# A change to a kernel

A Trainium2 kernel in Tile. Each change is traced through the code before it is run; then its result is given, and at the end why.

## The inputs

The reference program's inputs, by name, type and shape:

~~~text
x: float32 [4, 56, 56, 256]
L0_conv_wq: float32 [256, 256]
L0_conv_bq: float32 [256]
L0_conv_wk: float32 [256, 256]
L0_conv_bk: float32 [256]
L0_conv_wv: float32 [256, 256]
L0_conv_bv: float32 [256]
L0_conv_wo: float32 [256, 256]
L0_conv_bo: float32 [256]
L1_conv_global_feat: float32 [8, 256]
L1_conv_pos: float32 [8, 1024, 3]
L1_conv_W_adj: float32 [256, 256]
L1_conv_W_aff: float32 [256, 256]
L1_conv_b_aff: float32 [256]
L1_conv_ln_gamma: float32 [256]
L1_conv_ln_beta: float32 [256]
L2_conv_w_qkv: float32 [256, 768]
L2_conv_b_qkv: float32 [768]
L2_conv_w_proj: float32 [256, 256]
L2_conv_b_proj: float32 [256]
L2_conv_rpb0: float32 [4, 13, 13]
L2_conv_rpb1: float32 [4, 13, 13]
L3_conv_qkv_weight: float32 [768, 256]
L3_conv_qkv_bias: float32 [768]
L3_conv_proj_weight: float32 [256, 256]
L3_conv_proj_bias: float32 [256]
L3_conv_rel_bias_table: float32 [169, 8]
L3_conv_rel_index: int32 [2401]
~~~

## The kernel

This version passes the check below. Parts that the changes do not touch are left out, as marked.

~~~python
from contextlib import ExitStack, contextmanager
import numpy as np
import concourse.bass as bass
import concourse.tile as tile
from concourse import mybir
from concourse._compat import with_exitstack
from concourse.masks import make_identity
FP = mybir.dt.float32
I32 = mybir.dt.int32
AF = mybir.ActivationFunctionType
ALU = mybir.AluOpType
AX = mybir.AxisListType
PSUM = bass.MemoryType.PSUM
NIMG = 4
S = 56
T = S * S
C = 256
P = 128
CC = C // P
HD = 32
NH = 8
SCALE = HD ** -0.5
NCH = 7
CH = T // NCH
QT = 112
NT = T // QT
PAD = S + 6
KP = 2 * PAD
G2 = S // 2
WN = 49
WC = 8 * WN
# ... lines 32 to 34 left out
NEG = -1e30
SUM_MAX = 1e15
TR, TC = 8, 14
NTC = S // TC
# ... lines 39 to 48 left out
QT2 = TR2 * TC
WC2 = TR2 * S
NSB = S // (2 * TR2)
# ... lines 52 to 83 left out
    ok = (dr >= 0) & (dr <= 6) & (dc >= 0) & (dc <= 6)
# ... lines 85 to 89 left out
    for a, b, i, j, r0, nr, c0, n, rows, first, at in types:
# ... lines 91 to 109 left out
    pr, pc = np.divmod(np.arange(QT), G2)
# ... lines 111 to 115 left out
    m3 = np.full((98, 4, 98), NEG, f)
# ... lines 117 to 130 left out
def fused_blocks(ctx: ExitStack, tc: tile.TileContext, d: dict, watch=None):
    nc = tc.nc
    out = d["out"]
    const = ctx.enter_context(tc.tile_pool(name="const", bufs=1))
    psum = None
    @contextmanager
    def psum_banks():
        nonlocal psum
        with tc.tile_pool(name="psum", bufs=2, space=PSUM, reuse_waits="tile") as psum:
            yield
        psum = None
    dram = ctx.enter_context(tc.tile_pool(name="dram", bufs=1, space=bass.MemoryType.DRAM))
    def ps_s():
        return psum.tile([P, 2, 512], FP, tag="s", name="ps_s")
    def ps_t():
        return psum.tile([P, 512], FP, tag="t", name="ps_t")
    def ps_m():
        return psum.tile([P, 512], FP, tag="m", name="ps_m")
    xT = const.tile([P, CC, T], FP, name="xT")
# ... lines 150 to 161 left out
    wqkv3, wp3 = weight("wqkv3", 3 * C), weight("wp3", C)
    vec = const.tile([P, 10, CC], FP, name="vec")
    nc.scalar.dma_start(out=vec, in_=d["vec"])
    bk0, bo0, bk2, bp2, bk3, bp3, adj = (vec[:, i, :] for i in range(7))
    qbias = const.tile([P, 3, CC], FP, name="qbias")
    nc.vector.tensor_scalar_mul(qbias, vec[:, 7:10, :], SCALE)
    bc = const.tile([P, 6, C], FP, name="bc")
    nc.scalar.dma_start(out=bc, in_=d["bc"].rearrange("(o n) c -> o n c", o=1).to_broadcast([P, 6, C]))
    bv0, bv2, bv3, baff, gamma, beta = (bc[:, i, :] for i in range(6))
    if not watch:
        real = const.tile([KP, 3], FP, name="real")
        nc.scalar.dma_start(out=real, in_=d["c_real"])
        bv0p = const.tile([KP, 3, C], FP, name="bv0p")
        for i in range(3):
            nc.vector.tensor_scalar_mul(bv0p[:, i, :], bv0[:KP], real[:, i:i + 1])
    ident = const.tile([P, P], FP, name="ident")
    make_identity(nc, ident)
    ndiag = const.tile([QT, QT], FP, name="ndiag")
    nc.vector.tensor_scalar_mul(ndiag, ident[:QT, :QT], NEG)
    ones = const.tile([P, P], FP, name="ones")
    nc.vector.memset(ones, 1.0)
    mhalf = const.tile([P, CC], FP, name="mhalf")
    nc.vector.memset(mhalf, -0.5)
    group = const.tile([P, P], FP, name="group")
    nc.scalar.dma_start(out=group, in_=d["c_group"])
    if not watch:
        m0 = const.tile([QT, 1, 8 * PAD], FP, name="m0")
        nc.scalar.dma_start(out=m0[:, 0, :], in_=d["c_m0"])
    if not watch:
        m1 = const.tile([QT, 4, 8, S], FP, name="m1")
        m1e = const.tile([QT, 4, 12, S], FP, name="m1e")
# ... lines 193 to 199 stand in the diff
            width = src.shape[2]
            flip = sp.tile([QT, QT], FP, tag=f"flip{n}", name="flip")
            nc.scalar.dma_start(out=flip, in_=d[f"c_flip{n}"])
            mk = sp.tile([QT, mask.shape[1]], FP, tag="mk", name="mk", bufs=2)
            nc.scalar.dma_start(out=mk, in_=mask)
            for h in range(4):
                hank = sp.tile([QT, nk, n], FP, tag="hank", name="hank", bufs=4)
                for qr in range(rows_q):
                    nc.sync.dma_start(
                        out=hank[qr * n:(qr + 1) * n],
                        in_=bass.AP(src.tensor, src[h, first - qr, 0].offset, [[1, n], [width, nk], [1, n]]))
                step = 512 // n
                for k in range(0, nk, step):
                    kk = min(step, nk - k)
                    pm = ps_m()
                    nc.tensor.matmul(pm[:QT, :kk * n], lhsT=flip, rhs=hank[:, k:k + kk, :],
                                     start=True, stop=True)
                    mv = mk.rearrange("p (k c) -> p k c", c=n)
                    mv = mv.to_broadcast([QT, kk, n]) if mv.shape[1] == 1 else mv[:, k:k + kk, :]
                    nc.vector.tensor_tensor(dst[:, h, k:k + kk, :],
                                            pm[:QT, :kk * n].rearrange("p (k c) -> p k c", c=n), mv, ALU.add)
        if not watch:
# ... lines 222 to 227 left out
        idx = sp.tile([P, WN * WN], I32, name="idx")
        nc.scalar.dma_start(out=idx, in_=d["relidx"].to_broadcast([P, WN * WN]))
        idxf = sp.tile([P, WN, WN], FP, name="idxf")
        nc.vector.tensor_copy(idxf.rearrange("p a b -> p (a b)"), idx)
        row = sp.tile([P, 2], I32, name="row")
        nc.gpsimd.iota(row, pattern=[[P, 2]], base=0, channel_multiplier=1)
        rowf = sp.tile([P, 2], FP, name="rowf")
        nc.vector.tensor_copy(rowf, row)
        hot = sp.tile([P, 2, WN, 98], FP, name="hot")
        tab = sp.tile([P, 2, NH], FP, name="tab")
        nc.scalar.dma_start(out=tab[:, 0], in_=d["table"][:P])
        nc.scalar.dma_start(out=tab[:NR - P, 1], in_=d["table"][P:])
# ... lines 240 to 246 stand in the diff
            for a, n in ((0, P), (1, NR - P)):
                nc.tensor.matmul(pb[:98, k * NH:(k + 1) * NH], lhsT=hot[:n, a, k, :], rhs=tab[:n, a, :],
                                 start=(a == 0), stop=(a == 1))
        base = sp.tile([98, NH, WN], FP, name="base")
# ... lines 251 to 261 stand in the diff
        gst = pool.tile([P, CC, 2], FP, name="gn_gst")
        dv = pool.tile([P, CC], FP, name="gn_dv")
        for h in range(CC):
            for c in range(NCH):
                nc.vector.bn_stats(out=st[:, h, c, :], in_=xT[:, h, c * CH:(c + 1) * CH])
            nc.vector.bn_aggr(out=mv[:, h, :], in_=st[:, h].rearrange("p a b -> p (a b)"))
        pm = ps_m()
        nc.tensor.matmul(pm[:, :CC], lhsT=group, rhs=mv[:, :, 0], start=True, stop=True)
        nc.vector.tensor_copy(gst[:, :, 0], pm[:, :CC])
        nc.vector.tensor_tensor(dv, mv[:, :, 0], gst[:, :, 0], ALU.subtract)
        nc.vector.tensor_tensor(dv, dv, dv, ALU.mult)
        nc.vector.tensor_tensor(dv, dv, mv[:, :, 1], ALU.add)
        pv = ps_m()
        nc.tensor.matmul(pv[:, :CC], lhsT=group, rhs=dv, start=True, stop=True)
# ... lines 276 to 282 stand in the diff
    def project(w, col, rhs, n):
        pm = ps_m()
        for h in range(CC):
            nc.tensor.matmul(pm[:, :n], lhsT=w[:, h, col:col + P], rhs=rhs(h),
                             start=(h == 0), stop=(h == CC - 1))
        return pm[:, :n]
    def evac(i, dst, src):
        if i % 2:
            nc.vector.tensor_copy(dst, src)
        else:
            nc.scalar.copy(dst, src)
    def attend(pool, width, head, units, po, sums):
        q, k, mask, v = units
        nk = mask.shape[2]
        s = ps_s()
        for j in range(2):
            nc.tensor.matmul(s[:QT, j, :nk], lhsT=q(head + j), rhs=k(head + j), start=True, stop=True)
        lg = pool.tile([QT, 2, width], FP, tag="lg", name="lg", bufs=3)
        lv = lg[:, :, :nk]
        nc.vector.tensor_tensor(lv, s[:QT, :, :nk], mask, ALU.add)
        nm = pool.tile([QT, 2], FP, tag="nm", name="nm", bufs=4)
        nc.vector.tensor_reduce(nm, lv, AX.X, ALU.max, negate=True)
        for j in range(2):
            nc.scalar.activation(lv[:, j], lv[:, j], AF.Exp, bias=nm[:, j:j + 1], scale=1.0,
                                 accum_out=sums[:, head + j:head + j + 1])
# ... lines 308 to 321 left out
    def finish_tile(pool, po, sums, n, store):
        rs = pool.tile([P, NH], FP, tag="rs", name="rs", bufs=2)
# ... lines 324 to 333 left out
    def out_project(w, bias, attn, g, half=None):
# ... lines 335 to 340 left out
    def layer0():
        with tc.tile_pool(name="l0", bufs=1) as big, tc.tile_pool(name="l0w", bufs=2) as pool, psum_banks():
            gst = group_stats(big)
            kT = big.tile([P, CC, PAD, PAD], FP, name="kT0")
# ... lines 345 to 351 left out
                xn = pool.tile([P, CC, 8, PAD], FP, tag="xn", name="xn0")
# ... lines 353 to 372 left out
            for g in range(NCH):
                xn = pool.tile([P, CC, 8 * PAD], FP, tag="xn", name="xnq0")
                qT = pool.tile([P, CC, CH], FP, tag="q", name="q0")
                attn = pool.tile([P, CC, CH], FP, tag="attn", name="attn0")
# ... lines 377 to 395 left out
    def attend_quads(pool, units):
        def logits(w):
            nk, nq, nu = w["nk"], w["nq"], len(w["pieces"])
            w["first"]()
            w["e"] = []
            s = [psum.tile([P, 2, 512], FP, tag=f"s{a}", name="ps_sq", bufs=1) for a in range(2)]
            for u, (k, q, *_) in enumerate(w["pieces"]):
                for j in range(4):
                    nc.tensor.matmul(s[j // 2][:nk, j % 2, u * nq:(u + 1) * nq], lhsT=k(j), rhs=q(j),
                                     start=True, stop=True)
            for a in range(2):
                e = pool.tile([P, 2, w["width"]], FP, tag=f"e{a}", name=f"e{a}", bufs=2)
                ev, sv = e[:nk, :, :nu * nq], s[a][:nk, :, :nu * nq]
                if a == 0:
                    nc.vector.tensor_tensor(ev, sv, w["mask"].to_broadcast([nk, 2, nu * nq]), ALU.add)
                    nc.scalar.activation(ev, ev, AF.Exp)
                else:
                    nc.scalar.activation(ev, sv, AF.Exp)
                    nc.gpsimd.tensor_tensor(ev, ev, w["emask"].to_broadcast([nk, 2, nu * nq]), ALU.mult)
                w["e"].append(e)
        def products(w):
            nk, nq = w["nk"], w["nq"]
            for k in range(2):
                for u, (_, _, v, start, stop) in enumerate(w["pieces"]):
                    po = w["o"](k, u)
                    for j in range(4):
                        nc.tensor.matmul(
                            po[j * HD:(j + 1) * HD], lhsT=ones[:nk, :HD] if k else v(j),
                            rhs=w["e"][j // 2][:nk, j % 2, u * nq:(u + 1) * nq], start=start, stop=stop)
            w["done"]()
        held = None
        for w in units:
            logits(w)
            w["fill"]()
            if held:
                products(held)
            held = w
        products(held)
    def spread(units, steps):
        n = len(units)
        for i, w in enumerate(units):
            mine = steps[i * len(steps) // n:(i + 1) * len(steps) // n]
# ... lines 438 to 443 stand in the diff
        with tc.tile_pool(name="l0", bufs=1) as big, tc.tile_pool(name="l0w", bufs=2) as pool, psum_banks():
            gst = group_stats(big)
            m0t = big.tile([P, 2, width], FP, name="m0t")
            for a in range(2):
                nc.sync.dma_start(out=m0t[:, a, :], in_=d["c_m0t"][a])
            outside = big.tile([P, 9, QT], FP, name="outside")
            nc.sync.dma_start(out=outside, in_=d["c_outside"].rearrange("(o n) q -> o n q", o=1).to_broadcast([P, 9, QT]))
            kE = big.tile([P, CC, 2, S, 17], FP, name="kE0")
            kI = big.tile([P, CC, 2, S, 20], FP, name="kI0")
            vd = dram.tile([T, C], FP, name="vd0")
            q, attns = {}, {}
            def project_rows(g):
                xn = pool.tile([P, CC, CH], FP, tag="xn", name="xn0")
                for h in range(CC):
                    normalise(xn[:, h, :], xT[:, h, g * CH:(g + 1) * CH], gst, h)
                qT = q[g] = pool.tile([P, CC, CH], FP, tag="q", name="q0", bufs=3)
                v = pool.tile([QT, 4, C], FP, tag="v", name="v0", bufs=1)
                def values(a):
                    pm = ps_m()
                    for j in range(2):
                        k = 2 * a + j
                        for h in range(CC):
                            nc.tensor.matmul(pm[:QT, j * C:(j + 1) * C], lhsT=xn[:, h, k * QT:(k + 1) * QT],
                                             rhs=wv0[:, h, :], start=(h == 0), stop=(h == CC - 1))
                    nc.vector.tensor_tensor(
                        v[:, 2 * a:2 * a + 2, :], pm[:QT, :].rearrange("p (j c) -> p j c", c=C),
                        bv0[:QT].rearrange("p (o c) -> p o c", o=1).to_broadcast([QT, 2, C]), ALU.add)
                    if a == 1:
                        nc.sync.dma_start(out=vd[g * CH:(g + 1) * CH, :].rearrange("(k p) c -> p k c", p=QT), in_=v)
                def keys(m):
                    pm = project(wk0, m * P, lambda h: xn[:, h, :], CH)
                    rows = pm.rearrange("p (r c) -> p r c", c=S)
                    for i in range(NTC):
                        c0, n = key_range(i, TC)
                        dst = (kE if i in (0, NTC - 1) else kI)[:, m, i // 2, TR * g:TR * (g + 1), :]
                        nc.scalar.activation(dst, rows[:, :, c0:c0 + n], AF.Identity, bias=bk0[:, m:m + 1])
                def queries(m):
                    pm = project(wq0, m * P, lambda h: xn[:, h, :], CH)
                    nc.scalar.activation(
                        qT[:, m, :].rearrange("p (t r c) -> p t r c", t=NTC, c=TC),
                        pm.rearrange("p (r t c) -> p t r c", t=NTC, c=TC),
                        AF.Identity, bias=qbias[:, 0, m:m + 1], scale=SCALE)
                return [lambda f=f, m=m: f(m) for f in (values, keys, queries) for m in range(2)]
            def quads(g, t):
                ty = (tile_type(g, NCH), tile_type(t, NTC))
                (r0, nr), (c0, n) = key_range(g, TR), key_range(t, TC)
                _, _, _, _, _, _, rows, first, at = by_type[ty]
                nk, nu = rows * n, len(first)
                kk = (kE if t in (0, NTC - 1) else kI)[:, :, t // 2].rearrange("p q r c -> p q (r c)")
                box = {}
                def gather():
                    box["v"] = pool.tile([P, 3, C], FP, tag="vp", name="vp0", bufs=3)
                    for u, k0 in enumerate(first):
                        src = vd[(r0 + k0) * S:, :]
                        nc.sync.dma_start(out=box["v"][:nk, u, :], in_=bass.AP(
                            src.tensor, vd[(r0 + k0) * S + c0, 0].offset, [[S * C, rows], [C, n], [1, C]]))
                def output(hq, k):
                    if hq + k == 0:
                        box["o"] = psum.tile([P, 512], FP, tag="o", name="ps_o")
                    return box["o"][:, (2 * hq + k) * QT:(2 * hq + k + 1) * QT]
                def finish():
                    pv = box["o"][:, :4 * QT].rearrange("p (q k c) -> p q k c", q=CC, c=QT)
                    rs = pool.tile([P, CC, QT], FP, tag="rs", name="rs0")
                    if ty == (1, 1):
                        nc.vector.reciprocal(rs, pv[:, :, 1, :])
                    else:
                        nc.vector.tensor_tensor(
# ... lines 511 to 517 stand in the diff
                        rs.rearrange("p q (r c) -> p q r c", c=TC), ALU.mult)
                def quad(hq):
                    def piece(u):
                        k0 = (r0 + first[u]) * n
                        return (lambda j: kk[j * HD:(j + 1) * HD, hq, k0:k0 + nk],
                                lambda j: q[g][j * HD:(j + 1) * HD, hq, t * QT:(t + 1) * QT],
                                lambda j: box["v"][:nk, u, (4 * hq + j) * HD:(4 * hq + j + 1) * HD],
                                u == 0, u == nu - 1)
                    return dict(
                        pieces=[piece(u) for u in range(nu)], nk=nk, nq=QT, width=3 * QT,
                        mask=m0t[:nk, 0:1, at:at + nu * QT], emask=m0t[:nk, 1:2, at:at + nu * QT],
                        o=lambda k, u: output(hq, k) if u == 0 else box["o"][:, (2 * hq + k) * QT:(2 * hq + k + 1) * QT],
                        first=no_step, done=no_step)
                a, b = quad(0), quad(1)
                a["first"], b["done"] = gather, finish
                return [a, b]
            def stream():
                for g in range(NCH):
                    steps = project_rows(g + 2) if g + 2 < NCH else [no_step] * 2
                    if g:
                        steps[2:2] = [lambda m=m: out_project(wo0, bo0, attns[g - 1], g - 1, m) for m in range(CC)]
                    attns[g] = pool.tile([P, CC, CH], FP, tag="attn", name="attn0")
                    yield from spread([w for t in range(NTC) for w in quads(g, t)], steps)
            for g in range(2):
                for step in project_rows(g):
                    step()
            attend_quads(pool, stream())
            out_project(wo0, bo0, attns[NCH - 1], NCH - 1)
    def layer1():
        with tc.tile_pool(name="l1", bufs=1) as big, tc.tile_pool(name="l1w", bufs=2) as pool, psum_banks():
            gst = group_stats(big)
# ... lines 549 to 617 left out
                mv = pool.tile([QT, 2], FP, tag="mv", name="mv1")
# ... lines 619 to 635 left out
        with tc.tile_pool(name="l2", bufs=1) as big, tc.tile_pool(name="l2w", bufs=2) as pool, psum_banks():
# ... lines 637 to 648 left out
                xn = pool.tile([P, CC, 10 * S], FP, tag="xn", name="xn2")
# ... lines 650 to 690 left out
                xn = pool.tile([P, CC, 10 * S], FP, tag="xn", name="xnq2")
                q1 = pool.tile([P, CH], FP, tag="q1", name="q1")
                q2 = pool.tile([P, 2, 2, 4, G2], FP, tag="q2", name="q2")
                attn = pool.tile([P, CC, CH], FP, tag="attn", name="attn2")
# ... lines 695 to 750 left out
    def layer2_direct():
        (types1, w1), (types2, w2) = window_types(S), window_types(G2)
        with tc.tile_pool(name="l2", bufs=1) as big, tc.tile_pool(name="l2w", bufs=2) as pool, psum_banks():
# ... lines 754 to 763 left out
            def project_rows(c):
                xn = pool.tile([P, CC, WC2], FP, tag="xn", name="xn2")
# ... lines 766 to 771 left out
                def values(a):
                    pm = ps_m()
                    for j in range(2):
                        k = 2 * a + j
                        for h in range(CC):
                            nc.tensor.matmul(pm[:QT2, j * C:(j + 1) * C], lhsT=xn[:, h, k * QT2:(k + 1) * QT2],
                                             rhs=wqkv2[:, h, 2 * C:], start=(h == 0), stop=(h == CC - 1))
                    nc.vector.tensor_tensor(
                        v[:, 2 * a:2 * a + 2, :], pm[:QT2, :].rearrange("p (j c) -> p j c", c=C),
                        bv2[:QT2].rearrange("p (o c) -> p o c", o=1).to_broadcast([QT2, 2, C]), ALU.add)
                    if a == 1:
                        nc.sync.dma_start(out=vd[c * WC2:(c + 1) * WC2, :].rearrange("(k p) c -> p k c", p=QT2), in_=v)
                def keys(m):
                    pm = project(wqkv2, C + m * P, lambda h: xn[:, h, :], WC2)
                    rows = pm.rearrange("p (r c) -> p r c", c=S)
                    act = lambda o, i: nc.scalar.activation(o, i, AF.Identity, bias=bk2[:, m:m + 1])
                    if m == 0:
                        for i in range(NTC):
                            c0, n = window_range(i, TC, S)
                            dst = (kE if i in (0, NTC - 1) else kI)[:, i // 2]
                            act(dst[:, TR2 * c:TR2 * (c + 1), :], rows[:, :, c0:c0 + n])
                    else:
                        for a in range(2):
                            r = (a - TR2 * c) % 2
                            i0 = (TR2 * c + r) // 2
                            i1 = i0 + (TR2 - r + 1) // 2
                            for t in range(2):
                                src = rows[:, r::2, 22 * t:22 * t + 34].rearrange("p i (j b) -> p b i j", b=2)
                                act(k2[:, a, t, :, i0:i1, :], src)
                def queries(m):
                    pm = project(wqkv2, m * P, lambda h: xn[:, h, :], WC2)
                    nc.scalar.activation(qc[:, m, :], pm, AF.Identity, bias=qbias[:, 1, m:m + 1], scale=SCALE)
                return [lambda f=f, m=m: f(m) for f in (values, keys, queries) for m in range(2)]
            def quads(g, i):
                box = {}
                grids = lambda a: a.rearrange("p (i a j b) -> p a b i j", a=2, b=2, j=G2)
                def quad(m):
# ... lines 809 to 814 left out
                    _, _, _, _, rows, first, at = types[tile_type(y, n // TR2), tile_type(t, n // TC)]
                    (r0, _), (c0, nc_) = window_range(y, TR2, n), window_range(t, TC, n)
                    at += at0
                    nk, nu = rows * nc_, len(first)
                    if m == 0:
# ... lines 820 to 822 left out
                        v0, sr, sc = (r0 * S + c0) * C, S * C, C
                    else:
                        kk = k2[:, a, t, b].rearrange("p r c -> p (r c)")
                        qq = grids(q[g][:, 1, :])[:, a, b, :, t * TC:(t + 1) * TC]
                        v0, sr, sc = ((2 * r0 + a) * S + 2 * c0 + b) * C + P, 2 * S * C, 2 * C
                    def gather():
                        box[m] = pool.tile([P, 3, P], FP, tag="vp", name="vp2", bufs=3)
                        for u, k0 in enumerate(first):
                            src = vd[:, :]
                            nc.sync.dma_start(out=box[m][:nk, u, :], in_=bass.AP(
                                src.tensor, src.offset + v0 + k0 * sr, [[sr, rows], [sc, nc_], [1, P]]))
                    def output(k, u):
                        if m + k + u == 0:
                            box["o"] = psum.tile([P, 512], FP, tag="o", name="ps_o")
                        return box["o"][:, (2 * m + k) * QT2:(2 * m + k + 1) * QT2]
                    def piece(u):
                        k0 = (r0 + first[u]) * nc_
                        return (lambda j: kk[j * HD:(j + 1) * HD, k0:k0 + nk],
                                lambda j: qq[j * HD:(j + 1) * HD],
                                lambda j: box[m][:nk, u, j * HD:(j + 1) * HD], u == 0, u == nu - 1)
                    return dict(
                        pieces=[piece(u) for u in range(nu)], nk=nk, nq=QT2, width=3 * QT2,
                        mask=bias[:nk, 0:2, at:at + nu * QT2], emask=bias[:nk, 2:4, at:at + nu * QT2],
                        o=output, first=gather, done=finish if m else no_step)
                def finish():
# ... lines 848 to 855 stand in the diff
                                :, i // NTC, :, i % NTC * TC:(i % NTC + 1) * TC]),
                            (1, grids(attns[g][:, 1, :])[:, a, b, :, t * TC:(t + 1) * TC])):
                        nc.vector.tensor_tensor(
                            dst, pv[:, m, 0, :].rearrange("p (r c) -> p r c", c=TC),
                            rs[:, m, :].rearrange("p (r c) -> p r c", c=TC), ALU.mult)
                return [quad(0), quad(1)]
            def project_out(g):
                def step(m, y):
                    sl = slice(y * WC2, (y + 1) * WC2)
                    pm = project(wp2, m * P, lambda h: attns[g][:, h, sl], WC2)
                    xs = xT[:, m, (2 * g + y) * WC2:(2 * g + y + 1) * WC2]
                    nc.vector.scalar_tensor_tensor(xs, pm, bp2[:, m:m + 1], xs, ALU.add, ALU.add)
                return [lambda m=m, y=y: step(m, y) for y in range(2) for m in range(CC)]
            def stream():
                for g in range(NSB):
                    steps = [f for c in (2 * g + 3, 2 * g + 4) if c < 2 * NSB for f in project_rows(c)]
                    if g:
                        steps = [no_step] * (not steps) + steps
                        steps[1:1] = project_out(g - 1)
                    attns[g] = pool.tile([P, CC, 2 * WC2], FP, tag="attn", name="attn2")
                    yield from spread([w for i in range(8) for w in quads(g, i)], steps)
            for c in range(3):
                for step in project_rows(c):
                    step()
            attend_quads(pool, stream())
            for step in project_out(NSB - 1):
                step()
    def layer3(store_rows):
        with tc.tile_pool(name="l3", bufs=1) as big, tc.tile_pool(name="l3w", bufs=2) as pool, psum_banks():
            gst = group_stats(big)
            for wr in range(8):
                rows = [(0, 7, 7 * wr + 3)] if wr < 7 else [(0, 4, S - 4), (4, 3, 0)]
                def pieces(win, h):
                    for i0, n, r0 in rows:
                        img = xT[:, h, r0 * S:(r0 + n) * S].rearrange("p (r c) -> p r c", c=S)
# ... lines 891 to 894 left out
                xn = pool.tile([P, CC, WC], FP, tag="xn", name="xn3")
# ... lines 896 to 898 left out
                qT = pool.tile([P, CC, WC], FP, tag="q", name="q3")
                kT = pool.tile([P, CC, WC], FP, tag="k", name="k3")
# ... lines 901 to 918 left out
                ty = 2 * (wr == 7)
                for head in range(0, NH, 2):
# ... lines 921 to 929 left out
                    mk = m3[:, :, head:head + 2, :]
# ... lines 931 to 933 left out
                    nc.vector.tensor_tensor(lg[:, :, 3, :], sv[:, :, 3, :], mk[:, ty + 1], ALU.add)
                    mx = pool.tile([98, 2, 4, 1], FP, tag="mx", name="mx3")
                    nc.vector.tensor_reduce(mx.rearrange("p j w o -> p j (w o)"), lg, AX.X, ALU.max)
                    nc.gpsimd.tensor_tensor(lg, lg, mx.to_broadcast([98, 2, 4, 98]), ALU.subtract)
                    nc.scalar.activation(lg, lg, AF.Exp)
                    nc.vector.tensor_reduce(sums[:, :, head:head + 2].rearrange("p w j -> p j w"), lg, AX.X, ALU.add)
                    for j in range(2):
# ... lines 941 to 944 left out
                        at = pool.tile([98, WC], FP, tag="at", name="at3", bufs=3)
                        evac(j, at, pt[:98, :WC])
                        for p in range(4):
                            nc.tensor.matmul(po[p // 2][:98, (p % 2) * C + h * HD:(p % 2) * C + (h + 1) * HD],
                                             lhsT=at[:, p * 98:(p + 1) * 98], rhs=v[:, p, h * HD:(h + 1) * HD],
                                             start=True, stop=True)
                attn = pool.tile([P, CC, WC], FP, tag="attn", name="attn3")
                for p in range(4):
                    finish_tile(pool, po[p // 2][:98, (p % 2) * C:(p % 2 + 1) * C], sums[:, p, :], 98,
                                lambda h, src: evac(h, attn[:, h, p * 98:(p + 1) * 98], src))
                for m in range(CC):
                    pm = project(wp3, m * P, lambda h: attn[:, h, :], WC)
                    pr = pool.tile([P, WC], FP, tag="pr", name="pr3")
                    nc.scalar.activation(pr, pm, AF.Identity, bias=bp3[:, m:m + 1])
                    for w, x in pieces(pr.rearrange("p (w i j) -> p w i j", i=7, j=7), m):
# ... lines 960 to 965 stand in the diff
                              in_=xT[:, :, r0 * S:(r0 + n) * S])
            if b + 1 < NIMG:
                load_rows(b + 1, r0, n)
        if watch:
# ... lines 970 to 992 stand in the diff
    qr, qc = np.divmod(np.arange(QT2), TC)
    for i, j, (r0, _), (c0, nc_), rows, first, at in types.values():
        y, x = TR2 * i + qr, TC * j + qc
        y0, x0 = np.clip(y - 3, 0, n - 7), np.clip(x - 3, 0, n - 7)
        kr, kc = np.divmod(np.arange(rows * nc_), nc_)
        for u, k0 in enumerate(first):
            ky, kx = (r0 + k0 + kr)[:, None], (c0 + kc)[:, None]
            ok = (ky >= y0) & (ky <= y0 + 6) & (kx >= x0) & (kx <= x0 + 6)
            if u:
                ok &= (k0 + kr >= first[u - 1] + rows)[:, None]
            a, b = np.nonzero(ok)
            m[a, :, at + u * QT2 + b] = rpb[:, (ky - y)[a, b] + 6, (kx - x)[a, b] + 6].T
    return m
def _arrays(i):
# ... lines 1007 to 1009 left out
    g["x"] = f(np.asarray(i["x"]).reshape(NIMG, T, C).transpose(0, 2, 1))
# ... lines 1011 to 1015 left out
    g["wqkv3"] = f(np.asarray(i["L3_conv_qkv_weight"]).T)
    g["wp3"] = f(np.asarray(i["L3_conv_proj_weight"]).T)
# ... lines 1018 to 1024 left out
        g[f"rpb{k}"] = f(np.pad(np.asarray(i[f"L2_conv_rpb{k}"]), ((0, 0), (0, 0), (n - 7, n - 7))))
    g["bias2"] = f(np.concatenate([_bias2(np.asarray(i[f"L2_conv_rpb{k}"]), n) for k, n in ((0, S), (1, G2))], axis=2))
    g["table"] = f(i["L3_conv_rel_bias_table"])
    g["relidx"] = f(np.asarray(i["L3_conv_rel_index"]).reshape(1, WN * WN))
    g.update(_constants())
    return g
def _build(arrays):
    import concourse.bacc as bacc
    nc = bacc.Bacc("TRN2", target_bir_lowering=False, num_devices=1)
    d = {n: nc.dram_tensor("in_" + n, a.shape, mybir.dt.from_np(a.dtype), kind="ExternalInput").ap()
         for n, a in arrays.items()}
    d["out"] = nc.dram_tensor("out_x", (NIMG, C, T), FP, kind="ExternalOutput").ap()
    with tile.TileContext(nc) as tc:
# ... lines 1038 to 1044 stand in the diff
                unsafe(tc, wp, watch, flag)
            again = nc.values_load(flag)
            with tc.If(again > 0):
                fused_blocks(tc, d)
    return nc
def kernel(**inputs):
    from concourse.bass_utils import run_bass_kernel_spmd
    arrays = _arrays(inputs)
    nc = _build(arrays)
    r = run_bass_kernel_spmd(nc, [{"in_" + n: a for n, a in arrays.items()}], core_ids=[0])
    y = np.asarray(r.results[0]["out_x"])
    return np.ascontiguousarray(y.transpose(0, 2, 1)).reshape(NIMG, S, S, C)
~~~

## The check

Each version is built for the chip and then run in the instruction-level simulator with its race detector on. The run must end, and the outputs must be finite and agree with the reference within bounds. A version can fail by a data race, a semaphore race, a deadlock, NaN or inf, wrong values, a read of memory that it has not written, or a refusal by the build. The simulator fills memory that was never written with NaN and refuses most reads of bytes that still belong to an earlier tile. Tile gives a tile its slot at its first write; tiles of one tag take their slots in the order in which the code first writes them, while other ready work may be reordered; a deadlock over slots is found when the kernel is built.

## Change 1, to the kernel above

~~~diff
--- before.py
+++ after.py
@@ -193,7 +193,10 @@
         m2 = const.tile([QT, 4, 10, G2], FP, name="m2")
         m2first = const.tile([QT, 4, 7, G2], FP, name="m2first")
         m2last = const.tile([QT, 4, 7, G2], FP, name="m2last")
-    m3 = const.tile([98, 4, NH, 98], FP, name="m3")
+    if watch:
+        m3d = dram.tile([98, 2, NH, 4, 98], FP, name="m3d")
+    else:
+        m3 = const.tile([98, 4, NH, 98], FP, name="m3")
     with tc.tile_pool(name="setup", bufs=1) as sp, psum_banks():
         def toeplitz(dst, src, n, rows_q, first, mask):
             nk = dst.shape[2]
@@ -240,7 +243,7 @@
         for a, n in ((0, P), (1, NR - P)):
             for w in range(2):
                 nc.vector.tensor_scalar(
-                    hot[:n, a, :, w * WN:(w + 1) * WN], idxf[:n].rearrange("p q k -> p k q"),
+                    hot[:n, a, :, w * WN:(w + 1) * WN], idxf[:n] if watch else idxf[:n].rearrange("p q k -> p k q"),
                     rowf[:n, a:a + 1], None, ALU.is_equal)
         pb = ps_m()
         for k in range(WN):
@@ -251,11 +254,20 @@
         nc.vector.tensor_copy(base, pb[:98, :WN * NH].rearrange("p (k h) -> p h k", h=NH))
         t3 = sp.tile([98, 4, 98], FP, name="t3")
         nc.scalar.dma_start(out=t3, in_=d["c_m3"])
+        if watch:
+            m3 = sp.tile([98, 2, NH, 4, 98], FP, name="m3t")
         for ty in range(4):
             for w in range(2):
                 sl = slice(w * WN, (w + 1) * WN)
-                nc.vector.tensor_tensor(
-                    m3[:, ty, :, sl], base, t3[:, ty:ty + 1, sl].to_broadcast([98, NH, WN]), ALU.add)
+                for pair in ([3] if ty % 2 else range(3)) if watch else [None]:
+                    nc.vector.tensor_tensor(
+                        m3[:, ty // 2, :, pair, sl] if watch else m3[:, ty, :, sl],
+                        base, t3[:, ty:ty + 1, sl].to_broadcast([98, NH, WN]), ALU.add)
+        if watch:
+            for a in range(2):
+                mv = m3[:, a].rearrange("p (q j) w k -> p q j (w k)", j=4)[:, :, 2:4]
+                nc.scalar.activation(mv, mv, AF.Exp)
+            nc.sync.dma_start(out=m3d, in_=m3)
     def group_stats(pool):
         st = pool.tile([P, CC, NCH, 6], FP, name="gn_st")
         mv = pool.tile([P, CC, 2], FP, name="gn_mv")
@@ -276,7 +288,8 @@
         nc.vector.tensor_scalar_add(dv, pv[:, :CC], GN_EPS)
         nc.gpsimd.tensor_tensor(gst[:, :, 1], dv, mhalf, ALU.pow)
         if watch:
-            nc.gpsimd.tensor_tensor(watch[1], watch[1], gst, ALU.add)
+            w = watch[1].rearrange("p (h a) -> p h a", h=CC)
+            nc.gpsimd.tensor_tensor(w, w, gst, ALU.add)
         return gst
     def normalise(dst, src, gst, h):
         nc.vector.tensor_scalar(dst, src, gst[:, h, 0:1], gst[:, h, 1:2], ALU.subtract, ALU.mult)
@@ -438,6 +451,9 @@
             w["fill"] = lambda mine=mine: [f() for f in mine]
             yield w
     no_step = lambda: None
+    def seen(rs):
+        w = watch[0][:, :rs.shape[1]]
+        nc.gpsimd.tensor_tensor(w, w, rs, ALU.add)
     def layer0_direct():
         *types, width = tile_types()
         by_type = {(a, b): rest for a, b, *rest in types}
@@ -511,7 +527,7 @@
                             rs, pv[:, :, 1, :],
                             outside[:, 3 * ty[0] + ty[1]:3 * ty[0] + ty[1] + 1, :].to_broadcast([P, CC, QT]), ALU.add)
                         nc.vector.reciprocal(rs, rs)
-                    nc.gpsimd.tensor_tensor(watch[0], watch[0], rs, ALU.add)
+                    seen(rs.rearrange("p q c -> p (q c)"))
                     nc.vector.tensor_tensor(
                         attns[g].rearrange("p q (r t c) -> p q t r c", t=NTC, c=TC)[:, :, t],
                         pv[:, :, 0, :].rearrange("p q (r c) -> p q r c", c=TC),
@@ -848,8 +864,7 @@
                     pv = box["o"][:, :4 * QT2].rearrange("p (q k c) -> p q k c", q=CC, c=QT2)
                     rs = pool.tile([P, CC, QT2], FP, tag="rs", name="rs2")
                     nc.vector.reciprocal(rs, pv[:, :, 1, :])
-                    w = watch[0][:, :, :QT2]
-                    nc.gpsimd.tensor_tensor(w, w, rs, ALU.add)
+                    seen(rs.rearrange("p q c -> p (q c)"))
                     (a, b), t = divmod(i // 2, 2), i % 2
                     for m, dst in (
                             (0, attns[g][:, 0, :].rearrange("p (y r c) -> p y r c", y=2, c=S)[
@@ -960,6 +975,94 @@
                         nc.gpsimd.tensor_tensor(x, x, w, ALU.add)
                 for _, n, r0 in rows:
                     store_rows(r0, n)
+    def layer3_direct(b, store_rows):
+        with tc.tile_pool(name="l3", bufs=1) as big, tc.tile_pool(name="l3w", bufs=2) as pool, psum_banks():
+            gst = group_stats(big)
+            m3 = big.tile([98, 2, NH, 4 * 98], FP, name="m3l")
+            nc.sync.dma_start(out=m3, in_=m3d.rearrange("p a h w k -> p a h (w k)"))
+            qkv, attns = {}, {}
+            def image_rows(wr):
+                return [(0, 7, 7 * wr + 3)] if wr < 7 else [(0, 4, S - 4), (4, 3, 0)]
+            def parts(wr, win, h):
+                win = win.rearrange("p (w i j) -> p w i j", i=7, j=7)
+                for i0, n, r0 in image_rows(wr):
+                    img = xT[:, h, r0 * S:(r0 + n) * S].rearrange("p (r c) -> p r c", c=S)
+                    yield (win[:, 0:7, i0:i0 + n, :].rearrange("p w i j -> p i w j"),
+                           img[:, :, 3:52].rearrange("p r (w j) -> p r w j", j=7))
+                    yield win[:, 7, i0:i0 + n, 0:4], img[:, :, 52:56]
+                    yield win[:, 7, i0:i0 + n, 4:7], img[:, :, 0:3]
+            def project_rows(wr):
+                xn = pool.tile([P, CC, WC], FP, tag="xn", name="xn3")
+                for h in range(CC):
+                    for w, x in parts(wr, xn[:, h, :], h):
+                        normalise(w, x, gst, h)
+                qT = pool.tile([P, CC, WC], FP, tag="q", name="q3")
+                kT = pool.tile([P, CC, WC], FP, tag="k", name="k3")
+                v = pool.tile([98, 4, C], FP, tag="v", name="v3")
+                qkv[wr] = qT, kT, v
+                def keys(m):
+                    pm = project(wqkv3, C + m * P, lambda h: xn[:, h, :], WC)
+                    nc.scalar.activation(kT[:, m, :], pm, AF.Identity, bias=bk3[:, m:m + 1])
+                def queries(m):
+                    pm = project(wqkv3, m * P, lambda h: xn[:, h, :], WC)
+                    nc.scalar.activation(qT[:, m, :], pm, AF.Identity, bias=qbias[:, 2, m:m + 1], scale=SCALE)
+                def values(a):
+                    pm = ps_m()
+                    for j in range(2):
+                        p = 2 * a + j
+                        for h in range(CC):
+                            nc.tensor.matmul(pm[:98, j * C:(j + 1) * C], lhsT=xn[:, h, p * 98:(p + 1) * 98],
+                                             rhs=wqkv3[:, h, 2 * C:], start=(h == 0), stop=(h == CC - 1))
+                    nc.vector.tensor_tensor(
+                        v[:, 2 * a:2 * a + 2, :], pm[:98, :].rearrange("p (j c) -> p j c", c=C),
+                        bv3[:98].rearrange("p (o c) -> p o c", o=1).to_broadcast([98, 2, C]), ALU.add)
+                return [lambda f=f, m=m: f(m) for m in range(2) for f in (keys, queries, values)]
+            def quad(wr, hq):
+                qT, kT, v = qkv[wr]
+                box = {}
+                def output(k, u):
+                    if k + u == 0:
+                        box["o"] = psum.tile([P, 2, 512], FP, tag="o", name="ps_o", bufs=1)
+                    return box["o"][:, k, u * 98:(u + 1) * 98]
+                def finish():
+                    rs = pool.tile([P, WC], FP, tag="rs", name="rs3")
+                    nc.vector.reciprocal(rs, box["o"][:, 1, :WC])
+                    seen(rs)
+                    i = (b * 8 + wr) * 2 + hq
+                    nc.vector.scalar_tensor_tensor(attns[wr][:, hq, :], box["o"][:, 0, :WC], 1.0, rs, ALU.mult, ALU.mult,
+                                                   accum_out=watch[2][:, i:i + 1])
+                def piece(u):
+                    sl = slice(u * 98, (u + 1) * 98)
+                    hr = lambda j: slice(j * HD, (j + 1) * HD)
+                    return (lambda j: kT[hr(j), hq, sl], lambda j: qT[hr(j), hq, sl],
+                            lambda j: v[:, u, (4 * hq + j) * HD:(4 * hq + j + 1) * HD], True, True)
+                mk = m3[:, wr // 7, 4 * hq:4 * hq + 4, :]
+                return dict(pieces=[piece(u) for u in range(4)], nk=98, nq=98, width=WC, mask=mk[:, 0:2, :],
+                            emask=mk[:, 2:4, :], o=output, first=no_step, done=finish)
+            def project_out(wr):
+                def step(m):
+                    pm = project(wp3, m * P, lambda h: attns[wr][:, h, :], WC)
+                    pr = pool.tile([P, WC], FP, tag="pr", name="pr3")
+                    nc.scalar.activation(pr, pm, AF.Identity, bias=bp3[:, m:m + 1])
+                    for w, x in parts(wr, pr, m):
+                        nc.gpsimd.tensor_tensor(x, x, w, ALU.add)
+                    if m == CC - 1:
+                        for _, n, r0 in image_rows(wr):
+                            store_rows(r0, n)
+                return [lambda m=m: step(m) for m in range(CC)]
+            def stream():
+                for wr in range(8):
+                    steps = project_rows(wr + 1) if wr < 7 else [no_step] * 2
+                    if wr:
+                        n = len(steps) // 2
+                        steps[n:n] = project_out(wr - 1)
+                    attns[wr] = pool.tile([P, CC, WC], FP, tag="attn", name="attn3")
+                    yield from spread([quad(wr, hq) for hq in range(CC)], steps)
+            for step in project_rows(0):
+                step()
+            attend_quads(pool, stream())
+            for step in project_out(7):
+                step()
     for b in range(NIMG):
         def store_rows(r0, n):
             nc.sync.dma_start(out=out[b].rearrange("(h p) t -> p h t", p=P)[:, :, r0 * S:(r0 + n) * S],
@@ -970,23 +1073,26 @@
             layer0_direct()
             layer1()
             layer2_direct()
+            layer3_direct(b, store_rows)
         else:
             layer0()
             layer1()
             layer2()
-        layer3(store_rows)
+            layer3(store_rows)
 def unsafe(tc, pool, watch, flag):
     nc = tc.nc
-    t = pool.tile([P, 4], FP, name="bounds")
+    n = len(watch)
+    t = pool.tile([P, n + 2], FP, name="bounds")
     for i, w in enumerate(watch):
-        nc.vector.tensor_reduce(t[:, i:i + 1], w, AX.XY, ALU.add)
-    nc.vector.tensor_scalar(t[:, 0:2], t[:, 0:2], SUM_MAX, None, ALU.is_le)
-    nc.vector.tensor_tensor(t[:, 2:3], t[:, 0:1], t[:, 1:2], ALU.mult)
-    nc.vector.memset(t[:, 3:4], 1.0)
+        nc.vector.tensor_reduce(t[:, i:i + 1], w, AX.X, ALU.add)
+    nc.vector.tensor_tensor(t[:, :n], t[:, :n], t[:, :n], ALU.mult)
+    nc.vector.tensor_scalar(t[:, :n], t[:, :n], SUM_MAX ** 2, None, ALU.is_le)
+    nc.vector.tensor_reduce(t[:, n:n + 1], t[:, :n], AX.X, ALU.min)
+    nc.vector.memset(t[:, n + 1:], 1.0)
     with tc.tile_pool(name="psum_end", bufs=1, space=PSUM) as ps:
-        n = ps.tile([1, 1], FP, name="n_safe")
-        nc.tensor.matmul(n, lhsT=t[:, 2:3], rhs=t[:, 3:4], start=True, stop=True)
-        nc.vector.tensor_scalar(flag, n, P - 0.5, None, ALU.is_lt)
+        ok = ps.tile([1, 1], FP, name="n_safe")
+        nc.tensor.matmul(ok, lhsT=t[:, n:n + 1], rhs=t[:, n + 1:], start=True, stop=True)
+        nc.vector.tensor_scalar(flag, ok, P - 0.5, None, ALU.is_lt)
 def _bias2(rpb, n):
     types, width = window_types(n)
     m = np.full((P, 4, width), NEG, np.float32)
@@ -1038,7 +1144,7 @@
         with tc.tile_pool(name="flag", bufs=1) as pool:
             flag = pool.tile([1, 1], I32, name="flag")
             with tc.tile_pool(name="watch", bufs=1) as wp:
-                watch = [wp.tile([P, CC, n], FP, name=f"watch{n}") for n in (QT, 2)]
+                watch = [wp.tile([P, n], FP, name=f"watch{n}") for n in (WC, 2 * CC, 2 * NIMG * 8)]
                 for w in watch:
                     nc.vector.memset(w, 0.0)
                 fused_blocks(tc, d, watch)
~~~

### Trace

1. Hunks in order.
- `m3`: under `watch` a DRAM tile `m3d` [98,2,NH,4,98] replaces the const tile.
- `hot`: under `watch`, `idxf` is read without the `p q k -> p k q` rearrange.
- Mask build: setup tile `m3t`, a `pair` loop, Exp on heads j=2:4 of each group of four, DMA to `m3d`.
- `group_stats`: `watch[1]` viewed as [P,CC,2].
- `seen(rs)`: GpSimd add into `watch[0][:, :width]`, used in layers 0 and 2.
- `layer3_direct`: pool tags xn, q, k, v, rs, pr, attn, e0, e1; PSUM tags s0, s1, m, o ([P,2,512], bufs=1); `accum_out` into `watch[2]`.
- Call site; `unsafe` over n watches; watch shapes [P,392], [P,4], [P,64].

2. Mask layout. The old `hot[n,a,k,q]` is `idx[q,k]==n`, so `base[q,h,k]`. The new one gives `hot[n,a,k,x] = idx[k,x]==n`, so `base[x,h,k] = table[idx[k,x]]`: partition x is the key, the free index the query. `logits` uses `lhsT=k(j), rhs=q(j)`, so scores have keys on partitions, which matches. `t3` is not transposed; its builder (lines 117 to 130) is left out, so its symmetry is not shown.

3. Is `m3t` fully written? ty=0: a=0, pairs 0,1,2; ty=1: a=0, pair 3; ty=2: a=1, pairs 0,1,2; ty=3: a=1, pair 3; each for w=0,1, covering 98 columns. All of [98,2,8,4,98] is written before Exp and the DMA. This agrees with `ty = 2 * (wr == 7)` and `mk[:, ty + 1]` for pair 3, and `wr // 7` is 1 only at wr=7. Exp touches heads 2,3,6,7; `emask=mk[:, 2:4, :]` of `4*hq:4*hq+4` reads those heads, and `mask` the raw heads 0,1,4,5. exp(-1e30) is 0, finite.

4. `m3d` is written once in setup and read per image by a DMA; both go through the pool tile, so Tile tracks the dependency. The name `m3` is rebound locally in `layer3_direct`. Size: 2·8·392·4 = 25088 bytes per partition, against 12544 freed from const; the total cannot be formed, since weights are left out.

5. PSUM banks in `layer3_direct`: s0 2, s1 2, m 2 (bufs=2, one bank each), o 2·1 = 2. Total 8 of 8; `ps_t` and `ps_s` are not called. Score widths: 4·98 = 392 ≤ 512 per bank.

6. Slot order. Units run (0,0),(0,1),(1,0),… and `products(held)` follows the next unit's `logits` and `fill`. `steps`: wr=0 has 6 steps [k0,q0,v0,k1,q1,v1] of row 1, split 3/3. wr=1: n=3, giving [k0,q0,v0,o0,o1,k1,q1,v1], split 4/4, so unit (1,0) fills k0,q0,v0,o0 and unit (1,1) fills o1,k1,q1,v1. wr=7: [no,o0,o1,no], split 2/2, so unit (7,0) fills no,o0.
Tag v, two slots: v(2) is first written in the fill of (1,0) and takes the slot of v(0), whose last reader is `products((0,1))`, written in the code after that fill. `values(0)` matmuls precede those products, but only its Vector add needs the slot. Is there a cycle? `products((0,1))` needs e of (0,1), already made, and the single o slot, freed by `finish` of (0,0), traced earlier. It does not depend on v(2), and the scheduler holds the add until a slot is free, so no cycle is forced by v alone.

7. When is `attns[wr-1]` complete? `finish` writes `attns[wr][:, hq, :]` and runs as `w["done"]()` at the end of `products`. Trace order around wr=1:
- logits(0,0), fill; no products.
- logits(0,1), fill, products(0,0): writes `attns[0][:, 0, :]`.
- stream wr=1: `project_rows(2)`, `attns[1]` created.
- logits(1,0), fill = k0,q0,v0,o0, then products(0,1): writes `attns[0][:, 1, :]`.
Step o0 is `project(wp3, 0, lambda h: attns[0][:, h, :], WC)`, which loops `for h in range(CC)` and reads `attns[0][:, 1, :]`. In program order that read comes before products(0,1). Slice check: `mine = steps[0*8//2 : 1*8//2] = steps[0:4]`, and `steps[3:3] = project_out(0)` puts o0 at index 3. It falls in the first unit.

8. Does a line close it? In layer 0, `steps[2:2]` of 8 steps over 8 units places the projection in unit 2, after the last `finish` of the previous group. Here there are 2 units, and index 3 lies in unit 0. Dependencies follow trace order, so the matmul with h=1 waits for no writer of that half; the later write is ordered after the read. At wr=1 of image 0, `attns[0]` is a fresh tile with only half 0 written. Its half 1 was never written under that tile: the bytes are either untouched or left by tiles of earlier pools (layers 0 to 2, setup). The matmul reads 392 columns on 128 partitions of them. The same occurs at wr=2..6, where from wr=3 the slot holds the tile of two rows before, and at wr=7, where `steps[0:2]` = [no,o0]. Only `project_out(7)` after the loop and every o1 read complete data. The fault holds on every schedule.

9. Does the build stop earlier over slots? Extending step 6: in fill (1,0), v0's `pm` stays live until the v(2) slot frees; o0 takes the other m slot after q0 is evacuated. products(0,1) needs no m slot, so it can proceed, free v(0), and release the add. q(2) and k(2) take the slots of row 0, whose last reader logits(0,1) is traced earlier. `attns[2]` is first written in products(2,0), after o1 of row 0. A deadlock is not forced, although the v case leans on reordering: the add precedes `finish` of (0,1) on Vector but waits only for PE products.

10. Remaining places. `seen` widths: 2·112 = 224 and 392, within `watch[0]`; all operands in SBUF, legal for GpSimd. `i = (b*8+wr)*2+hq` runs 0 to 63, within 64 columns. `scalar_tensor_tensor` has one PSUM tensor input, which the Trainium skill ("PSUM — Partial Sum Buffer") allows for VectorE. Products use start and stop True on disjoint columns, so cleared written-bits do no harm. Four score matmuls use row groups j=0..3, two per `s` tile, in separate banks j%2. Tile names `watch392`, `watch4`, `watch64` differ. `unsafe`: t is [P,5], columns 0 to 4 all written before the matmul; `SUM_MAX ** 2` = 1e30 fits fp32.

11. Weighing. The read of `attns[wr-1][:, 1, :]` by o0 before products(wr-1,1) is certain, first met at image 0, wr=1. Since the layer 3 pools open over space released by earlier pools, and later trips reuse slots of earlier attn tiles, the simulator's refusal of such a read is the likeliest first stop. A build deadlock on tag v is possible but was not forced. The forecast is a read of memory not written under its tile.

Verdict before the run: it reads memory that it has not written, or goes out of bounds (chance of passing: 4 in 100).

### Result

The version read memory that it had not written, or went out of bounds.

~~~text
RuntimeError: Attempt to read data for sbuf tensor attn3_10169 (id: 1041) accessed memory that's potentially conflicting with
  - kE2_7100 (line 775, id: 777)
~~~

## Trying a fix

Steps 7 and 8 found it: sbuf tensor attn3_10169 is an `attns` tile of `layer3_direct`, read by o0 before its second half is written. kE2_7100 (line 775, id: 777) is the layer 2 tile whose old bytes lie there. Both projections must fall in the second unit.

~~~diff
--- before.py
+++ after.py
@@ -1055,5 +1055,5 @@
                     steps = project_rows(wr + 1) if wr < 7 else [no_step] * 2
                     if wr:
-                        n = len(steps) // 2
+                        n = len(steps) // 2 + 1
                         steps[n:n] = project_out(wr - 1)
                     attns[wr] = pool.tile([P, CC, WC], FP, tag="attn", name="attn3")
~~~

For wr=1 to 6 the split becomes k0,q0,v0,k1 and o0,o1,q1,v1; for wr=7 it becomes two empty steps, then o0,o1. Both projections thus follow the products that finish the previous row. No tile or space is added, and k1 takes the PSUM slot turn that o0 had. The v slot still relies on reordering, but the failing version was already built with it. Left-out values remain a small risk. Chance of passing: 90 in 100.

The patched version passed the check.

The run confirms that having both projections in the second unit closes the read, and that the v slot needs no change; the patched version was not run on a chip. The patch cures the fault: each projection now follows the last `finish` of its row in the code. It gives up o0 in the first unit, whose fill at wr=7 now holds only the two empty steps. The printed layer 0 stream needs no such mend.

## Why change 1 failed

Tile orders accesses as the code traces them, so a read traced before its only writer gets no wait. In `attend_quads`, `w["fill"]()` runs before `products(held)`, which makes a row's last half complete only after the next row's first fill. Layer 0 is protected because `steps[2:2]` lands in unit 2 or later of eight.

A chip would be harmed too (not run): stale bytes would be projected, added into `xT` and stored.

The trace in hindsight. Step 7 decided it: it set the h=1 read of `attns[0]` at index 3 of `steps[0:4]`, ahead of `products` of (0,1). Step 8 showed that no line closes it.

The message settles the doubt of step 8: the bytes belonged to an earlier tile and were not untouched. The runs also settle steps 6 and 9: the version was built, so tag v gave no deadlock, and the patched version keeps `values(0)` in the same unit. The space sum left open in step 4 fits. Step 2 rested on the left-out builder of `t3`; the patched version's agreement with the reference supports it. The `seen` widths of step 10 omit layer 2, whose `QT2` depends on a left-out constant.

To carry over. When a consumer step is inserted by index into a list that `spread` divides among units of a pipeline that runs products one unit late, compute the unit that receives it for the first, a middle and the last trip. Confirm that the last writer of every slice it reads is traced earlier.
